# A change to a kernel

A Trainium2 kernel in Tile. Each change is traced through the code before it is run; then its result is given, and at the end why.

## The inputs

From the reference program:

~~~python
kernel_name = 'mk_seq_preln_d2_jaxref_r8_4417a1'
~~~

The reference program's inputs, by name, type and shape:

~~~text
L0_attn_x: float32 [2, 1024, 128]
L0_attn_ln1_g: float32 [2, 128]
L0_attn_ln1_b: float32 [2, 128]
L0_attn_ln2_g: float32 [2, 128]
L0_attn_ln2_b: float32 [2, 128]
L0_attn_wq: float32 [2, 128, 128]
L0_attn_bq: float32 [2, 128]
L0_attn_wk: float32 [2, 128, 128]
L0_attn_bk: float32 [2, 128]
L0_attn_wv: float32 [2, 128, 128]
L0_attn_bv: float32 [2, 128]
L0_attn_wo: float32 [2, 128, 128]
L0_attn_w1: float32 [2, 128, 512]
L0_attn_b1: float32 [2, 512]
L0_attn_w2: float32 [2, 512, 128]
L0_ffn_wqkv: float32 [2, 128, 1536]
L0_ffn_q_scale: float32 [2, 64]
L0_ffn_k_scale: float32 [2, 64]
L0_ffn_wo: float32 [2, 512, 128]
L0_ffn_ln_g: float32 [2, 128]
L0_ffn_ln_b: float32 [2, 128]
L0_ffn_w1: float32 [2, 128, 682]
L0_ffn_b1: float32 [2, 682]
L0_ffn_w2: float32 [2, 341, 128]
L0_ffn_b2: float32 [2, 128]
L1_attn_qkv_w: float32 [128, 384]
L1_attn_qkv_b: float32 [384]
L1_attn_rq_w: float32 [128, 32]
L1_attn_rq_b: float32 [32]
L1_attn_rkv_w: float32 [128, 64]
L1_attn_rkv_b: float32 [64]
L1_attn_rout_w: float32 [32, 128]
L1_attn_rout_b: float32 [128]
L1_attn_out_w: float32 [128, 128]
L1_attn_out_b: float32 [128]
L1_attn_gl_w: float32 [8, 1]
L1_attn_gr_w: float32 [8, 1]
L1_ffn_Wr: float32 [128, 64]
L1_ffn_br: float32 [64]
L1_ffn_Wup: float32 [64, 128, 32]
L1_ffn_bup: float32 [64, 32]
L1_ffn_Wgate: float32 [64, 128, 32]
L1_ffn_bgate: float32 [64, 32]
L1_ffn_Wdown: float32 [64, 32, 128]
L1_ffn_bdown: float32 [64, 128]
~~~

## The kernel

This version passes the check below. Parts that the changes do not touch are left out, as marked.

~~~python
import math
from contextlib import ExitStack
import numpy as np
import concourse.bass as bass
import concourse.tile as tile
from concourse import mybir
from concourse._compat import with_exitstack
from concourse.masks import make_identity
F32 = mybir.dt.float32
BF16 = mybir.dt.bfloat16
AF = mybir.ActivationFunctionType
ALU = mybir.AluOpType
AX = mybir.AxisListType
P = 128
D = 128
S = 1024
NB = 2
MT = S // P
NT = NB * MT
NL = 2
# ... lines 21 to 23 left out
_COLS = {}
_ROWS = {}
def _lay(table, entries):
    at = 0
# ... lines 28 to 31 left out
NCOL = _lay(
# ... lines 33 to 40 left out
NROW = _lay(
# ... lines 42 to 49 left out
_SM = {}
# ... lines 51 to 54 left out
class K:
    def col(self, name, i=0, n=P):
        at, _ = _COLS[name]
        return self.cols[:n, at + i : at + i + 1]
    def row(self, name, i=0, n=None):
        at, size = _ROWS[name]
        return self.rows[:, at + i : at + i + (n or size)]
    def sm(self, name, i=0, n=1):
        at, _ = _SM[name]
        return self.small_c[:, at + i : at + i + n]
    def big(self):
        return self.ps_big.tile([P, 1024], F32, tag="big", name=self.name("big"))
    def tr(self):
        return self.ps_tr.tile([P, 512], F32, tag="tr", name=self.name("tr"))
    def mm(self):
        return self.ps_mm.tile([P, 512], F32, tag="mm", name=self.name("mm"))
    def name(self, base):
        self.n += 1
        return f"{base}{self.n}"
def layer_norm(k, pool, src, dst, n):
    nc = k.nc
    st = pool.tile([P, n, 6], F32, tag="ln_st", name=k.name("ln_st"))
    mv = pool.tile([P, n, 2], F32, tag="ln_mv", name=k.name("ln_mv"))
    rs = pool.tile([P, n], F32, tag="ln_rs", name=k.name("ln_rs"))
    for i in range(n):
        nc.vector.bn_stats(st[:, i, :], src[:, i, :])
        nc.vector.bn_aggr(mv[:, i, :], st[:, i, :])
    nc.scalar.activation(rs, mv[:, :, 1], AF.Sqrt, bias=k.eps)
    nc.vector.reciprocal(rs, rs)
    for i in range(n):
        nc.vector.tensor_scalar(
            dst[:, i, :], src[:, i, :], mv[:, i, 0:1], rs[:, i : i + 1], ALU.subtract, ALU.mult
        )
def to_features(k, src, dst, n, g=None, b=None):
    nc = k.nc
    for j in range(0, n, 4):
        ps = k.tr()
        for i in range(4):
            nc.tensor.transpose(ps[:, i * P : (i + 1) * P], src[:, j + i, :], k.ident)
        cut = dst[:, j * P : (j + 4) * P]
        if g is None:
            nc.scalar.copy(cut, ps)
        else:
            nc.scalar.activation(cut, ps, AF.Identity, bias=b, scale=g)
# ... lines 99 to 113 left out
def norm_tiles(k, pool, src, dst, n):
    nc = k.nc
    st = pool.tile([P, n, 6], F32, tag="ln_st", name=k.name("ln_st"))
    mv = pool.tile([P, n, 2], F32, tag="ln_mv", name=k.name("ln_mv"))
    rs = pool.tile([P, n], F32, tag="ln_rs", name=k.name("ln_rs"))
    for i in range(n):
        nc.vector.bn_stats(st[:, i, :], src[:, i, :])
        nc.vector.bn_aggr(mv[:, i, :], st[:, i, :])
    nc.gpsimd.tensor_scalar(rs, mv[:, :, 1], 1e-5, None, ALU.add)
    nc.gpsimd.tensor_tensor(rs, rs, k.mhalf[:, :n], ALU.pow)
    mn = pool.tile([P, n], F32, tag="ln_mn", name=k.name("ln_mn"))
    nc.gpsimd.tensor_scalar(mn, mv[:, :, 0], -1.0, None, ALU.mult)
    for i in range(n):
        nc.gpsimd.tensor_scalar(
            dst[:, i, :], src[:, i, :], mn[:, i : i + 1], rs[:, i : i + 1], ALU.add, ALU.mult
        )
# ... lines 130 to 137 left out
class BlockA:
    def __init__(self, k, es):
        nc = k.nc
        self.k = k
        self.p1 = es.enter_context(k.tc.tile_pool(name="a1", bufs=1))
        self.p2 = es.enter_context(k.tc.tile_pool(name="a2", bufs=2))
        self.p3 = es.enter_context(k.tc.tile_pool(name="a3", bufs=3))
        p1 = self.p1
        self.b1s = p1.tile([P, 8], F32, name="b1s")
        at = _COLS["a_b1"][0]
        nc.vector.tensor_scalar(self.b1s, k.cols[:, at : at + 8], 0.851, None, ALU.mult)
        self.bks = p1.tile([P, 2], F32, name="bks")
        at = _COLS["a_bk"][0]
        nc.vector.tensor_scalar(self.bks, k.cols[:, at : at + 2], 0.125, None, ALU.mult)
        self.last = lambda: None
        self.q, self.kk, self.v = [], [], []
        for b in range(NB):
            self.q.append(p1.tile([P, S], F32, name=f"q{b}"))
            self.kk.append(p1.tile([P, S], F32, name=f"kk{b}"))
            self.v.append(p1.tile([P, MT, D], F32, name=f"v{b}"))
    def x(self, b):
        return self.k.xi[:, b * MT : (b + 1) * MT]
    def features(self, b, g, bias):
        k = self.k
        x = self.x(b)
        xn = self.p2.tile([P, MT, D], F32, tag="xn", name=k.name("xn"))
        hT = self.p2.tile([P, S], F32, tag="hT", name=k.name("hT"))
        def half(j):
# ... lines 166 to 169 left out
    def prep(self, l, b):
        k, nc = self.k, self.k.nc
        hT, steps = self.features(b, k.col("a_g1", l), k.col("a_b1n", l))
        q, kk, v = self.q[b], self.kk[b], self.v[b]
        bv = k.row("a_bv", l * D, D)[:, None, :].to_broadcast([P, 4, D])
        def keys(j):
            cut = slice(j * 512, (j + 1) * 512)
# ... lines 177 to 181 left out
        def queries(j):
            cut = slice(j * 512, (j + 1) * 512)
# ... lines 184 to 202 left out
    def core(self, l, b, st):
        k, nc = self.k, self.k.nc
        q, kk, v = self.q[b], self.kk[b], self.v[b]
        def score(qt):
            s = k.ps_a.tile([P, 2, S], F32, tag="s", name=k.name("s"))
            for j in range(2):
                for h in range(2):
                    rows = slice(h * 64, (h + 1) * 64)
                    cut = slice(j * 512, (j + 1) * 512)
# ... lines 212 to 226 left out
        def value(qt):
# ... lines 228 to 244 left out
            cut = slice(qt % 4 * P, qt % 4 * P + P)
# ... lines 246 to 251 left out
        def project(g):
# ... lines 253 to 256 left out
            for t in range(4):
                for h in range(2):
                    rows = slice(h * 64, (h + 1) * 64)
# ... lines 260 to 263 left out
            rs = self.p3.tile([P, 2, 4], F32, tag="rs", name=k.name("rs"))
# ... lines 265 to 279 left out
    def mlp(self, l, b):
# ... lines 281 to 283 left out
        hid = self.p1.tile([P, 4, S], F32, tag="hid", name=k.name("hid"))
        def up(c, j):
            i = l * 4 + c
            cut = slice(j * 512, (j + 1) * 512)
            ps = k.mm()
            nc.tensor.matmul(
                ps, k.a_w1[:, l, c * P : (c + 1) * P], hT[:, cut], start=True, stop=True
            )
            sg = self.p2.tile([P, 512], F32, tag="sg", name=k.name("sg"))
            k.table_user = nc.scalar.activation(
                sg, ps, AF.Tanh, bias=self.b1s[:, i : i + 1], scale=0.851
            ).ins
            nc.gpsimd.tensor_scalar(sg, sg, 0.5, 0.5, ALU.mult, ALU.add)
            nc.vector.scalar_tensor_tensor(
                hid[:, c, cut], ps, k.col("a_b1", i), sg, ALU.add, ALU.mult
            )
        def down(j):
            ps = k.tr()
            for i in range(4):
                m = j * 4 + i
                for c in range(4):
                    nc.tensor.matmul(
                        ps[:, i * D : (i + 1) * D], hid[:, c, m * P : (m + 1) * P],
                        k.a_w2[:, l, c, :], start=(c == 0), stop=(c == 3),
                    )
            add_tiles(k, x[:, j * 4 : j * 4 + 4], ps)
# ... lines 310 to 316 left out
def stage_a(k, later):
    nc = k.nc
    with ExitStack() as es:
# ... lines 320 to 324 left out
        units = [(l, b, {}) for l in range(NL) for b in range(NB)]
        first(0)
        l, b, st = units[0]
# ... lines 328 to 331 left out
        for i, (l, b, st) in enumerate(units):
# ... lines 333 to 338 left out
        for b in range(NB):
            cut = slice(b * MT, (b + 1) * MT)
# ... lines 341 to 355 left out
class BlockB:
    def __init__(self, k, es):
        nc = k.nc
        self.k = k
        self.p1 = es.enter_context(k.tc.tile_pool(name="b1", bufs=1))
        self.p2 = es.enter_context(k.tc.tile_pool(name="b2", bufs=2))
        self.p3 = es.enter_context(k.tc.tile_pool(name="b3", bufs=3))
        self.since, self.last = [k.table_user], None
        self.v = [[self.p1.tile([P, 8, 65], F32, name=f"v{b}{i}") for i in range(3)] for b in range(NB)]
        self.vs = [[self.p1.tile([P, 8, 65], F32, name=f"vs{b}{i}") for i in range(2)] for b in range(NB)]
        for b in range(NB):
            for t in self.v[b]:
                nc.gpsimd.memset(t[:, :, 64:], 1.0)
        self.tabs = {}
        self.preload()
# ... lines 371 to 384 left out
    def tables(self, l):
# ... lines 386 to 389 left out
        for i, n in enumerate(("b_qks", "b_qksr")):
            dst = self.p2.tile([P, MT, 2, 64], F32, tag=f"tab{i}", name=k.name("tab"))
            for j in range(2):
                sc = k.row(n, (l * 2 + j) * 64, 64)[:, None, :].to_broadcast([P, MT, 64])
# ... lines 394 to 397 left out
    def prep(self, l, b, j, st):
# ... lines 399 to 405 left out
        ps = k.tr()
        for i in range(4):
            nc.tensor.transpose(ps[:, i * P : (i + 1) * P], self.x(b)[:, j * 4 + i, :], k.ident)
        for e in range(2):
            rows = slice(e * 64, e * 64 + 64)
            nc.scalar.copy(st["hT"][rows, j * 512 + e : j * 512 + e + 512], ps[rows])
    def project(self, l, b, m, st):
# ... lines 413 to 416 left out
        for j in range(2):
            cut = slice(j * 512, (j + 1) * 512)
# ... lines 419 to 454 left out
        flat = raw.rearrange("p h d -> p (h d)")
        nc.gpsimd.tensor_tensor(flat, flat, t2.rearrange("p j h d -> p (j h d)"), ALU.add)
        st["flat", m] = flat
    def score(self, l, b, m, st):
        k, nc = self.k, self.k.nc
        flat = st.pop(("flat", m))
        qT = self.p2.tile([P, 4, P], F32, tag="qT", name=k.name("qT"))
        kT = self.p2.tile([P, 4, 192], F32, tag=f"kT{b}", name=k.name("kT"))
# ... lines 463 to 465 left out
            nc.gpsimd.tensor_copy(kT[:, :, :64], st["kT"][:, :, 128:])
        for j in range(2):
            ps = k.tr()
            for c in range(4):
                at = j * 512 + c * P
# ... lines 471 to 478 left out
        for c in range(4):
            for w in range(2):
                for e in range(2):
                    rows = slice(e * 64, (e + 1) * 64)
# ... lines 483 to 487 left out
        nc.vector.tensor_reduce(nm, s4, AX.X, ALU.max, negate=True)
# ... lines 489 to 493 left out
        flat = pr.rearrange("p h t -> p (h t)")
# ... lines 495 to 521 left out
        ps = k.tr()
# ... lines 523 to 526 left out
        ps = k.mm()
# ... lines 528 to 533 left out
    def mlp(self, l, b, j, st):
        k, nc = self.k, self.k.nc
        x = self.x(b)
        t = slice(j * 4, j * 4 + 4)
        ps = k.tr()[:, :256].rearrange("p (i d) -> p i d", d=64)
# ... lines 539 to 549 left out
        nc.scalar.copy(xs[:, :, 64:], ps)
        norm_tiles(k, self.p3, xs, xs, 4)
        h2 = self.p2.tile([P, 512], F32, tag="h2", name=k.name("h2"))
        to_features(k, xs, h2, 4, k.col("b_g", l), k.col("b_b", l))
        b2 = k.row("b_b2", l * D, D)[:, None, :].to_broadcast([P, 4, D])
        nc.gpsimd.tensor_tensor(x[:, t], x[:, t], b2, ALU.add)
        hid = self.p1.tile([P, 3, 512], F32, tag="hid", name=k.name("hid"))
        gelus = []
        for c, (c0, cw) in enumerate(CH):
            ag = (k.mm(), k.tr())
# ... lines 560 to 565 left out
            ins = nc.scalar.activation(
                gl[:cw], ag[1][:cw], AF.Gelu, bias=k.col("b_b1g", l * 3 + c, cw)
            ).ins
            self.after(ins, [self.last] + self.since)
            gelus.append(ins)
            nc.vector.scalar_tensor_tensor(
                hid[:cw, c, :], ag[0][:cw], k.col("b_b1a", l * 3 + c, cw), gl[:cw], ALU.add, ALU.mult
# ... lines 573 to 575 left out
        ps = k.mm()
        for i in range(4):
            for c, (c0, cw) in enumerate(CH):
                nc.tensor.matmul(
                    ps[:, i * D : (i + 1) * D], hid[:cw, c, i * P : (i + 1) * P], k.b_w2[:cw, l, c, :],
# ... lines 581 to 583 left out
    def ticks(self, b):
        k, nc = self.k, self.k.nc
        sts = [{}, {}]
        n = NL * MT
        out = []
        for g in range(n + 4):
            def tick(g=g):
                for at, group in ((g - 2, self.mix), (g - 1, self.score), (g, self.project)):
                    if 0 <= at < n:
                        group(at // MT, b, at % MT, sts[at // MT])
                at = g - 3
                if at >= 0 and at % 4 == 3:
                    l, j = at // MT, at % MT // 4
# ... lines 597 to 599 left out
                    else:
                        cut = slice(b * MT + j * 4, b * MT + j * 4 + 4)
                        nc.gpsimd.tensor_tensor(k.xo[:, cut], k.xo[:, cut], k.xi[:, cut], ALU.add)
            out.append(tick)
        return [lambda j=j: self.prep(0, b, j, sts[0]) for j in range(2)], out
def stage_b(k):
    with ExitStack() as es:
        bl = BlockB(k, es)
        (p0, t0), (p1, t1) = bl.ticks(0), bl.ticks(1)
        for f in p0 + p1:
            f()
        lag = 2
        for i in range(len(t0) + lag):
            if i < len(t0):
                t0[i]()
            if i >= lag:
                t1[i - lag]()
def load_c(k, w, I):
    nc = k.nc
    k.c_qkv = w.tile([P, 384], F32, name="c_qkv")
    k.c_rq = w.tile([P, 32], F32, name="c_rq")
    k.c_rkv = w.tile([P, 64], F32, name="c_rkv")
    k.c_rout = w.tile([32, D], F32, name="c_rout")
    k.c_out = w.tile([P, D], F32, name="c_out")
    nc.sync.dma_start(k.c_qkv, I["L1_attn_qkv_w"])
    nc.sync.dma_start(k.c_rq, I["L1_attn_rq_w"])
# ... lines 626 to 645 stand in the diff
        self.p6 = es.enter_context(k.tc.tile_pool(name="c6", bufs=5))
    def steps(self, b):
        st = {}
        out = [lambda j=j: self.prep(b, j, st) for j in range(2)]
        out.append(lambda: self.latent_keys(b, st))
        last = None
        for m in range(MT):
            for slot in range(4):
                def both(m=m, slot=slot, last=last):
                    if last:
                        self.turn(b, *last, st)
                    self.score(b, m, slot, st)
                out.append(both)
                last = (m, slot)
            def end(m=m, last=last):
                self.turn(b, *last, st)
                self.values(b, m, st)
            out.append(end)
            last = None
            if m % 2:
# ... lines 666 to 671 stand in the diff
        t = slice(b * MT + j * 4, b * MT + j * 4 + 4)
# ... lines 673 to 679 stand in the diff
            st["local"], st["remote"] = new([P, MT, D], "local"), new([P, MT, D], "remote")
        x = k.xo[:, t]
        xn = self.p2.tile([P, 4, D], F32, tag="xn", name=k.name("xn"))
        norm_tiles(k, self.p3, x, xn, 4)
        nc.gpsimd.tensor_tensor(x, x, k.row("c_out")[:, None, :].to_broadcast([P, 4, D]), ALU.add)
        xT = st["xT"]
        to_features(k, xn, xT[:, cut], 4)
        for dst, wt, n, bias in (
            (st["qT"], k.c_qkv[:, :D], P, k.col("c_bq")),
            (st["kT"], k.c_qkv[:, D : 2 * D], P, k.col("c_bk")),
            (st["rqT"], k.c_rq, 32, k.col("c_rq", 0, 32)),
        ):
            ps = k.mm()
            nc.tensor.matmul(ps[:n], wt, xT[:, cut], start=True, stop=True)
            nc.scalar.activation(dst[:, cut], ps[:n], AF.Identity, bias=bias)
        ps = k.mm()
        for i in range(4):
            m = j * 4 + i
            nc.tensor.matmul(
                ps[:, i * D : (i + 1) * D], xT[:, m * P : (m + 1) * P], k.c_qkv[:, 2 * D :],
                start=True, stop=True,
            )
        for i in range(4):
            nc.vector.tensor_tensor(
                st["v"][:, j * 4 + i, :144].rearrange("p (h d) -> p h d", d=9)[:, :, :8],
                ps[:, i * D : (i + 1) * D].rearrange("p (h d) -> p h d", d=8),
                k.row("c_bv").rearrange("p (h d) -> p h d", d=8), ALU.add,
            )
    def latent_keys(self, b, st):
        k, nc = self.k, self.k.nc
        pooled = self.p2.tile([P, 2, 64], F32, tag="pooled", name=k.name("pooled"))
        nc.vector.tensor_reduce(
            pooled[:, 0, :], st["xT"].rearrange("p (c t) -> p c t", t=16), AX.X, ALU.add
# ... lines 713 to 715 left out
        ps = k.mm()
        nc.tensor.matmul(ps[:32, :64], k.c_rkv[:, :32], pooled[:, 0, :], start=True, stop=True)
        rk = self.p2.tile([32, 64], F32, tag="rk", name=k.name("rk"))
        nc.scalar.activation(rk, ps[:32, :64], AF.Identity, bias=k.col("c_rk", 0, 32))
        rkd = self.p2.tile([32, 4, 64], F32, tag="rkd", name=k.name("rkd"))
        for h in range(4):
            nc.vector.tensor_scalar(rkd[:, h, :], rk, k.sm("hm4", h)[:32], None, ALU.mult)
        ps = k.mm()
# ... lines 724 to 729 left out
        rb = k.row("c_rv").rearrange("p (c e d) -> p c e d", c=2, e=2)
        for e in range(2):
            rows = slice(e * 64, (e + 1) * 64)
            nc.vector.memset(rvd[rows, :, e, 8:], 1.0)
            nc.vector.tensor_tensor(
                rvd[rows, :, e, :8], rv[rows, :, e, :], rb[rows, :, e, :], ALU.add
            )
        st["rkd"], st["rvd"] = rkd, rvd
    def score(self, b, m, slot, st):
        k, nc = self.k, self.k.nc
        half, ip = slot // 2, slot % 2
        w = P if m == 0 else 2 * P
        lo = max(m - 1, 0)
        if slot == 0:
            qm = self.p2.tile([P, 4, P], F32, tag="qm", name=k.name("qm"))
            nc.gpsimd.tensor_tensor(
                qm, st["qT"][:, None, m * P : (m + 1) * P].to_broadcast([P, 4, P]),
                k.sm("hm4", 0, 4)[:, :, None].to_broadcast([P, 4, P]), ALU.mult,
            )
            st["qm"] = qm
        s = k.big().rearrange("p (g i t) -> p g i t", g=2, t=256)
# ... lines 751 to 753 left out
        for i in range(2):
            for g in range(2):
                rows = slice((2 * half + g) * 32, (2 * half + g) * 32 + 32)
                nc.tensor.matmul(
                    s[:, g, i, :w], st["qm"][rows, 2 * ip + i, :],
                    st["kT"][rows, lo * P : lo * P + w], start=False, stop=(i == 1),
# ... lines 760 to 762 left out
        nc.vector.tensor_reduce(nm, s, AX.X, ALU.max, negate=True)
        pr = self.p3.tile([P, 4, 256], F32, tag="pr", name=k.name("pr"))
        nc.vector.tensor_tensor(
            pr[:, :, :w], s, nm[:, :, None].to_broadcast([P, 4, w]), ALU.add
        )
        nc.scalar.activation(pr[:, :, :w], pr[:, :, :w], AF.Exp, scale=self.SCALE)
        st["pr", slot] = pr
    def turn(self, b, m, slot, st):
        k, nc = self.k, self.k.nc
        pr = st.pop(("pr", slot))
        nk = 1 if m == 0 else 2
        pT = self.p6.tile([P, 2, 4, P], F32, tag="pT", name=k.name("pT"))
        for t in range(nk):
            ps = k.tr()
            for c in range(4):
                nc.tensor.transpose(
                    ps[:, c * P : (c + 1) * P], pr[:, c, t * P : (t + 1) * P], k.ident
                )
            nc.scalar.copy(pT[:, t].rearrange("p c q -> p (c q)"), ps)
        st["pT", slot] = pT
    def values(self, b, m, st):
# ... lines 784 to 786 left out
        o = k.mm()
# ... lines 788 to 798 left out
        nc.scalar.copy(oT, o)
        ps = k.tr()
        for slot in range(4):
            cut = slice(slot * P, (slot + 1) * P)
            nc.tensor.transpose(ps[:, cut], oT[:, cut], k.ident)
        t3 = ps.rearrange("p (h r) -> p h r", r=32)
        sums = self.p3.tile([P, 16], F32, tag="sums", name=k.name("sums"))
        nc.vector.reciprocal(sums, t3[:, :, 8])
        if m == 0:
            nc.vector.tensor_scalar(sums, sums, k.sm("r1"), None, ALU.mult)
        nc.vector.tensor_tensor(
            st["local"][:, m, :].rearrange("p (h d) -> p h d", d=8), t3[:, :, :8],
            sums[:, :, None].to_broadcast([P, 16, 8]), ALU.mult,
        )
    def latent(self, b, m, st):
        k, nc = self.k, self.k.nc
        s = k.mm()
        for u in range(2):
            cut = s[:, u * 256 : (u + 1) * 256]
            nc.tensor.matmul(cut, k.identb, k.mask_l[:, m + u, :], start=True, stop=False)
            nc.tensor.matmul(
                cut, st["rqT"][:, (m + u) * P : (m + u + 1) * P],
# ... lines 821 to 824 left out
        nc.vector.tensor_reduce(nm, s, AX.X, ALU.max, negate=True)
        pr = self.p2.tile([P, 8, 64], F32, tag="prl", name=k.name("prl"))
        nc.vector.tensor_tensor(pr, s, nm[:, :, None].to_broadcast([P, 8, 64]), ALU.add)
        flat = pr.rearrange("p h t -> p (h t)")
        nc.scalar.activation(flat, flat, AF.Exp, scale=self.SCALE)
        ps = k.tr()
        for c in range(4):
            nc.tensor.transpose(ps[:, c * P : (c + 1) * P], flat[:, c * P : (c + 1) * P], k.ident)
        pT = self.p2.tile([P, 512], F32, tag="pTl", name=k.name("pTl"))
        nc.scalar.copy(pT, ps)
        o = k.mm()
# ... lines 836 to 842 left out
        nc.vector.reciprocal(sums, o[:, :, 8])
        if m == 0:
            nc.vector.tensor_scalar(sums[:, :4], sums[:, :4], k.sm("r16"), None, ALU.mult)
        lat = self.p2.tile([P, 64], F32, tag="lat", name=k.name("lat"))
        nc.vector.tensor_tensor(
            lat.rearrange("p (h d) -> p h d", d=8), o[:, :, :8],
            sums[:, :, None].to_broadcast([P, 8, 8]), ALU.mult,
        )
        lt = k.tr()
        for u in range(2):
            nc.tensor.transpose(lt[:32, u * P : (u + 1) * P], lat[:, u * 32 : u * 32 + 32], k.ident)
        latT = self.p2.tile([32, 256], F32, tag="latT", name=k.name("latT"))
        nc.scalar.copy(latT, lt[:32, :256])
        ps = k.mm()
        for u in range(2):
            nc.tensor.matmul(
                ps[:, u * D : (u + 1) * D], latT[:, u * P : (u + 1) * P], k.c_rout,
                start=True, stop=True,
            )
        nc.vector.tensor_tensor(
            st["remote"][:, m : m + 2, :], ps[:, :256].rearrange("p (i d) -> p i d", d=D),
            k.row("c_rout")[:, None, :].to_broadcast([P, 2, D]), ALU.add,
        )
    def gate(self, b, j, st):
        k, nc = self.k, self.k.nc
        t = slice(j * 4, j * 4 + 4)
# ... lines 869 to 875 stand in the diff
            )
            nc.vector.tensor_reduce(gs[:, i, :], pw, AX.X, ALU.add)
        g = gs[:, 0, :]
        nc.vector.tensor_tensor(g, g, gs[:, 1, :], ALU.add)
        nc.scalar.activation(g, g, AF.Tanh, scale=0.5)
        nc.gpsimd.tensor_scalar(g, g, 0.5, 0.5, ALU.mult, ALU.add)
        nc.gpsimd.tensor_tensor(local, local, remote, ALU.subtract)
        l3 = local.rearrange("p m (h d) -> p (m h) d", d=8)
        nc.gpsimd.tensor_tensor(l3, l3, g[:, :, None].to_broadcast([P, 64, 8]), ALU.mult)
        nc.gpsimd.tensor_tensor(local, local, remote, ALU.add)
        mT = self.p2.tile([P, 512], F32, tag="mT", name=k.name("mT"))
        to_features(k, local, mT, 4)
        ps = k.mm()
        for i in range(4):
            nc.tensor.matmul(
                ps[:, i * D : (i + 1) * D], mT[:, i * P : (i + 1) * P], k.c_out, start=True, stop=True
            )
        add_tiles(k, k.xo[:, b * MT + j * 4 : b * MT + j * 4 + 4], ps)
def load_d(k, w, I):
    nc = k.nc
    k.d_wr = w.tile([P, 64], F32, name="d_wr")
    k.d_up = w.tile([P, 2048], F32, name="d_up")
    k.d_gate = w.tile([P, 2048], F32, name="d_gate")
    k.d_down = w.tile([P, 16, D], F32, name="d_down")
    k.d_bdown = w.tile([P, 2, D], F32, name="d_bdown")
    nc.scalar.dma_start(k.d_wr, I["L1_ffn_Wr"])
    nc.scalar.dma_start(k.d_up, I["L1_ffn_Wup"])
    nc.scalar.dma_start(k.d_gate, I["L1_ffn_Wgate"])
    nc.scalar.dma_start(k.d_down, I["L1_ffn_Wdown"].rearrange("(c p) o -> p c o", p=P))
    nc.gpsimd.memset(k.d_bdown, 0.0)
    for h in range(2):
        nc.scalar.dma_start(k.d_bdown[h * 64 : (h + 1) * 64, h, :], I["L1_ffn_bdown"])
    k.d_sel = w.tile([P, 8, P], F32, name="d_sel")
    nc.scalar.dma_start(k.d_sel.rearrange("p c r -> p (c r)"), I["c_sel"])
    k.d_one = w.tile([P, 1], F32, name="d_one")
    nc.gpsimd.memset(k.d_one, 1.0)
def sort_pass(k, src, dst, kk, j, flip):
    nc = k.nc
    s, d = (t.rearrange("p (b h i) -> p b h i", h=2, i=j) for t in (src, dst))
# ... lines 915 to 1048 stand in the diff
    za, zb = zb, za
    j = 512
    while j >= 64:
        sort_pass(k, za, zb, 1024, j, False)
        za, zb = zb, za
        j //= 2
    nc.vector.tensor_scalar(zb, za, k.sm("sgn"), None, ALU.mult)
    z3 = zb.rearrange("p (c t) -> p c t", t=64)
    gs = new([P, 16], "gs")
    gm = new([P, 16], "gm")
    nc.vector.tensor_reduce(gs, z3, AX.X, ALU.add)
    every = new([P, 2048], "every")
    for j in range(4):
        ps = k.tr()
        for i in range(4):
            c = j * 4 + i
            nc.tensor.transpose(ps[:, i * P : (i + 1) * P], gs[:, c : c + 1].to_broadcast([P, P]), k.ident)
        nc.scalar.copy(every[:, j * 512 : (j + 1) * 512], ps)
    nc.vector.tensor_reduce(gm, z3, AX.X, ALU.min)
    junk = zab.rearrange("p a t -> p (a t)")
    n = new([P, 1], "n")
    above = new([P, 1], "above")
    piv = new([P, 1], "piv")
    pick = new([P, 16], "pick")
    step = 8
    nc.vector.memset(n, 8.0)
    for step in (8, 4, 2, 1, 0):
        nc.vector.scalar_tensor_tensor(
            pick, k.sm("lrank", 0, 16), n, gs, ALU.is_equal, ALU.mult, accum_out=piv
        )
        nc.vector.tensor_scalar(junk, every, piv, None, ALU.is_gt, ALU.add, accum_out=above)
        if step:
            nxt = step // 2 if step > 1 else 1
            nc.vector.tensor_scalar(above, above, 511.5, float(step), ALU.is_gt, ALU.mult)
            nc.vector.scalar_tensor_tensor(n, n, float(nxt), above, ALU.add, ALU.subtract)
        else:
            nc.vector.tensor_scalar(above, above, 511.5, None, ALU.is_gt)
            nc.vector.tensor_tensor(n, n, above, ALU.subtract)
    low = new([P, 1], "low")
    nc.vector.scalar_tensor_tensor(
        pick, k.sm("lrank", 0, 16), n, gs, ALU.is_equal, ALU.mult, accum_out=piv
# ... lines 1090 to 1092 left out
    ps = k.tr()
    nc.tensor.transpose(ps[:, :P], piv.to_broadcast([P, P]), k.ident)
    nc.vector.tensor_reduce(low, ps[:, :P], AX.X, ALU.min)
    gt = new([P, 16], "gt")
    eq = new([P, 16], "eq")
    cnt = new([P, 2], "cnt")
    one = new([P, 16], "one")
    nc.vector.memset(one, 1.0)
    nc.vector.tensor_scalar(gt, gs, low, None, ALU.is_gt, ALU.add, accum_out=cnt[:, 0:1])
    nc.vector.tensor_scalar(eq, gs, low, None, ALU.is_equal, ALU.add, accum_out=cnt[:, 1:2])
    ps = k.mm()
# ... lines 1104 to 1106 left out
    cs = new([P, 34], "cs")
    nc.vector.tensor_copy(cs, ps[:, :34])
    inc = new([P, 16], "inc")
    nc.vector.tensor_tensor_scan(inc, one, cs[:, 18:34], 0.0, ALU.mult, ALU.add)
    nc.vector.scalar_tensor_tensor(inc, inc, k.sm("sgn"), cs[:, 2:18], ALU.mult, ALU.add)
    nc.vector.scalar_tensor_tensor(inc, cs[:, 18:34], k.sm("h0n"), inc, ALU.mult, ALU.add)
    tot = new([P, 2], "tot")
    nc.vector.tensor_scalar(tot[:, 0:1], cs[:, 1:2], k.sm("h1"), None, ALU.mult)
    nc.vector.tensor_scalar(inc, inc, tot[:, 0:1], None, ALU.add)
    nc.vector.tensor_scalar(tot[:, 1:2], cs[:, 0:1], -1.0, 512.0, ALU.mult, ALU.add)
    nc.vector.scalar_tensor_tensor(eq, inc, tot[:, 1:2], eq, ALU.is_le, ALU.mult)
    nc.vector.scalar_tensor_tensor(gt, gt, 1.0, eq, ALU.mult, ALU.add, accum_out=cnt[:, 0:1])
    ps = k.mm()
    nc.tensor.matmul(ps[:, :1], k.mat["pair"], cnt[:, 0:1], start=True, stop=True)
    num = new([P, 1], "num")
    nc.vector.tensor_copy(num, ps[:, :1])
    thr = new([P, 1], "thr")
    nc.vector.scalar_tensor_tensor(
        eq, k.sm("rank", 0, 16), num, gm, ALU.is_equal, ALU.mult, accum_out=thr
    )
    ps = k.tr()
    nc.tensor.transpose(ps[:, :P], thr.to_broadcast([P, P]), k.ident)
    none = new([P, 1], "none")
    nc.vector.tensor_scalar(none, num, 0.0, 9.0, ALU.is_equal, ALU.mult)
    v = new([P, 1], "v")
    both = new([P, P], "both")
# ... lines 1133 to 1136 left out
    gtt, eqt, cum = zab[:, 0, :], zab[:, 1, :], every[:, :S]
    ones_s = every[:, S:]
    nc.vector.tensor_scalar(gtt, sT, v, None, ALU.is_gt, ALU.add, accum_out=cnt[:, 0:1])
    nc.vector.tensor_scalar(eqt, sT, v, None, ALU.is_equal, ALU.add, accum_out=cnt[:, 1:2])
    ps = k.mm()
    nc.tensor.matmul(ps[:, 0:1], k.mat["pair"], cnt[:, 0:1], start=True, stop=True)
    nc.tensor.matmul(ps[:, 1:2], k.mat["prev"], cnt[:, 1:2], start=True, stop=True)
    got = new([P, 2], "got")
# ... lines 1145 to 1147 left out
    room = new([P, 1], "room")
    nc.vector.scalar_tensor_tensor(room, num, 64.0, got[:, 0:1], ALU.mult, ALU.subtract)
    nc.vector.tensor_tensor(room, room, got[:, 1:2], ALU.subtract)
    nc.vector.scalar_tensor_tensor(eqt, cum, room, eqt, ALU.is_le, ALU.mult)
    nc.vector.tensor_tensor(gtt, gtt, eqt, ALU.add)
    nc.vector.tensor_tensor(sT, sT, gtt, ALU.mult)
    return sT
def setup(k, ctx, tc, I):
    nc = tc.nc
    k.nc, k.tc, k.n = nc, tc, 0
    k.wpool = ctx.enter_context(tc.tile_pool(name="w", bufs=1))
    k.ps_tr = ctx.enter_context(tc.tile_pool(name="ps_tr", bufs=2, space=bass.MemoryType.PSUM))
# ... lines 1160 to 1166 stand in the diff
    k.cols = w.tile([P, NCOL], F32, name="cols")
    nc.scalar.dma_start(k.cols, I["cols"])
    k.rows = w.tile([P, NROW], F32, name="rows")
    nc.scalar.dma_start(k.rows, I["rows"].partition_broadcast(P))
    k.ident = w.tile([P, P], F32, name="ident")
    make_identity(nc, k.ident)
    k.identb = w.tile([P, P], BF16, name="identb")
    nc.vector.tensor_copy(k.identb, k.ident)
    k.eps = w.tile([P, 1], F32, name="eps")
    nc.gpsimd.memset(k.eps, 1e-5)
    k.mhalf = w.tile([P, 2 * MT], F32, name="mhalf")
    nc.gpsimd.memset(k.mhalf, -0.5)
def constants(k, tmp, I):
    nc = k.nc
    w = k.wpool
    k.small_c = w.tile([P, NSM], F32, name="small_c")
    nc.sync.dma_start(k.small_c, I["c_small"])
    mats = w.tile([P, len(MATS), P], F32, name="mats")
    nc.sync.dma_start(mats, I["c_mats"].rearrange("n k m -> k n m"))
# ... lines 1186 to 1193 stand in the diff
    def masks():
        at = 0
        for t, n, rep in ((k.mask_b, P, 4), (k.mask_b0, P, 4), (k.mask_c, 256, 2), (k.mask_c0, P, 2)):
            dst = t if len(t.shape) == 3 else t.rearrange("p (r n) -> p r n", n=n)
            nc.gpsimd.tensor_copy(dst, mk[:, None, at : at + n].to_broadcast([P, rep, n]))
            at += n
        src = mk[:, at : at + 512].rearrange("p (m t) -> p m t", t=64)
        dst = k.mask_l.rearrange("p m (h t) -> p m h t", t=64)
        for h in range(4):
            nc.gpsimd.tensor_copy(dst[:, :, h, :], src)
    return masks
@with_exitstack
def tile_kernel(ctx: ExitStack, tc: tile.TileContext, I, out):
    k = K()
    setup(k, ctx, tc, I)
    with tc.tile_pool(name="wb", bufs=1) as wb:
        with tc.tile_pool(name="wa", bufs=1) as wa:
# ... lines 1211 to 1216 stand in the diff
        stage_b(k)
# ... lines 1218 to 1225 stand in the diff
    rad = ((f(1.0) + np.arange(S, dtype=f))[:, None] * freqs * f(math.pi)).astype(np.float64)
    cos, sin = np.cos(rad).astype(f), np.sin(rad).astype(f)
    sinu_s, sinu_c = np.tile(cos, (1, 2)), np.tile(sin, (1, 2))
    sign = np.where(np.arange(32) % 2 == 0, f(-1.0), f(1.0))
    rot = np.ones((2, 64, S), f)
    rot[:, :32, :] = (sinu_c + sign * sinu_s).T[None]
    rot = rot.reshape(P, S)
    half = np.arange(0, 64, 2, dtype=f)
    inv = (f(1.0) / np.power(f(10000.0), half / f(64.0))).astype(f)
    t = np.arange(S, dtype=f)
    fr = (t[:, None] * inv[None, :]).astype(np.float64)
    base = (half + f(0.4 * 64)) / f(1.4 * 64)
    power = (t - f(S // 2)) / f(32.0)
    sc = np.power(base[None, :], power[:, None]).astype(f)
    cos, sin = np.cos(fr).astype(f), np.sin(fr).astype(f)
    tab = np.empty((S, 4, 64), f)
    for j, a, b in ((0, cos * sc, sin * sc), (1, cos / sc, sin / sc)):
# ... lines 1243 to 1262 left out
    tile_i = np.arange(MT)[None, :, None]
# ... lines 1264 to 1281 left out
def layout(inputs):
    f = np.float32
    g = {n: np.asarray(v) for n, v in inputs.items()}
    def col(a):
        c = np.zeros((P, a.shape[0]), f)
        c[: a.shape[1]] = a.T
        return c
# ... lines 1289 to 1298 left out
    cols = {
# ... lines 1300 to 1306 left out
        "d_bup": g["L1_ffn_bup"].reshape(16, P), "d_bgate": g["L1_ffn_bgate"].reshape(16, P),
    }
    qks = np.stack([g["L0_ffn_q_scale"], g["L0_ffn_k_scale"]], 1)
    rows = {
# ... lines 1311 to 1313 left out
        "d_br": g["L1_ffn_br"],
# ... lines 1315 to 1347 left out
~~~

## The check

Each version is built for the chip and then run in the instruction-level simulator with its race detector on. The run must end, and the outputs must be finite and agree with the reference within bounds. A version can fail by a data race, a semaphore race, a deadlock, NaN or inf, wrong values, a read of memory that it has not written, or a refusal by the build. The simulator fills memory that was never written with NaN and refuses most reads of bytes that still belong to an earlier tile. Tile gives a tile its slot at its first write; tiles of one tag take their slots in the order in which the code first writes them, while other ready work may be reordered; a deadlock over slots is found when the kernel is built. The race detector takes semaphore waits and drains, with what follows from them, as order. Queue order serves between TensorE's matmuls and transposes, except in the row-tile case below; on another engine it does not order a compute instruction's write after an earlier compute instruction's read, whatever the distance. It also counts as data races, when nothing orders them, two engines on one PSUM bank and 32-partition quadrant, reads included; two matmuls from different row tiles of one tiling mode into one bank and quadrant; and two Pool instructions in which different Q7 cores both read or both write the same 16 partitions, the cores being counted from each operand's start partition. A wait on an engine's compute instruction covers its earlier compute instructions. Most reads of SBUF or PSUM bytes last written under another tensor's name are refused, padding included.

## Change 1, to the kernel above

~~~diff
--- before.py
+++ after.py
@@ -626,20 +626,23 @@
     nc.sync.dma_start(k.c_rkv, I["L1_attn_rkv_w"])
     nc.sync.dma_start(k.c_rout, I["L1_attn_rout_w"])
     nc.sync.dma_start(k.c_out, I["L1_attn_out_w"])
-def stage_c(k):
+def stage_c(k, front):
     with ExitStack() as es:
-        bl = BlockC(k, es)
+        bl = BlockC(k, es, front)
         t0, t1 = bl.steps(0), bl.steps(1)
         lag = 14
-        for i in range(len(t0) + lag):
+        for i in range(len(t1) + lag):
             if i < len(t0):
                 t0[i]()
             if i >= lag:
                 t1[i - lag]()
+            for f in front.todo[:2]:
+                f()
+            del front.todo[:2]
 class BlockC:
     SCALE = 1.0 / math.sqrt(8.0)
-    def __init__(self, k, es):
-        self.k = k
+    def __init__(self, k, es, front):
+        self.k, self.front = k, front
         self.p1 = es.enter_context(k.tc.tile_pool(name="c1", bufs=1))
         self.p2 = es.enter_context(k.tc.tile_pool(name="c2", bufs=2))
         self.p3 = es.enter_context(k.tc.tile_pool(name="c3", bufs=3))
@@ -666,6 +669,9 @@
                 out.append(lambda m=m: self.latent(b, m - 1, st))
             if m % 4 == 3:
                 out.append(lambda m=m: self.gate(b, m // 4, st))
+                out.append(lambda m=m: self.front.tiles(b, m // 4))
+                if b == NB - 1:
+                    out.append(lambda m=m: self.front.turn(m // 4))
         return out
     def prep(self, b, j, st):
         k, nc = self.k, self.k.nc
@@ -673,7 +679,8 @@
         cut = slice(j * 512, (j + 1) * 512)
         new = lambda shape, name: self.p2.tile(shape, F32, tag=name, name=k.name(name))
         if j == 0:
-            st["xT"], st["qT"], st["kT"] = new([P, S], "xT"), new([P, S], "qT"), new([P, S], "kT")
+            st["xT"] = self.p1.tile([P, S], F32, tag="xT", name=k.name("xT"))
+            st["qT"], st["kT"] = new([P, S], "qT"), new([P, S], "kT")
             st["rqT"] = new([32, S], "rqT")
             st["v"] = new([P, MT, 168], "v")
             nc.gpsimd.memset(st["v"], 1.0)
@@ -869,7 +876,7 @@
         local, remote = st["local"][:, t], st["remote"][:, t]
         gs = self.p2.tile([P, 2, 64], F32, tag="gs", name=k.name("gs"))
         for i, (a, wn) in enumerate(((local, "c_gl"), (remote, "c_gr"))):
-            pw = self.p2.tile([P, 64, 8], F32, tag="pw", name=k.name("pw"))
+            pw = self.p1.tile([P, 64, 8], F32, tag="pw", name=k.name("pw"))
             nc.gpsimd.tensor_tensor(
                 pw, a.rearrange("p m (h d) -> p (m h) d", d=8),
                 k.row(wn)[:, None, :].to_broadcast([P, 64, 8]), ALU.mult,
@@ -915,134 +922,156 @@
     far = s[:, :, 1, ::-1] if flip else s[:, :, 1, :]
     nc.vector.tensor_tensor(d[:, :, 0, :], s[:, :, 0, :], far, ALU.max)
     nc.vector.tensor_tensor(d[:, :, 1, :], s[:, :, 0, :], far, ALU.min)
-def stage_d(k, out):
+class Front:
+    def __init__(self, k, w):
+        self.k, self.w, self.todo = k, w, []
+        self.xT = w.tile([P, NB * S], F32, name="xTd")
+        self.sc = w.tile([P, MT, 2, 64], F32, name="sc")
+        self.sT = w.tile([P, S], F32, name="r_sT")
+        self.zab = w.tile([P, 2, S], F32, name="r_zab")
+    def tiles(self, b, j):
+        k, nc, w = self.k, self.k.nc, self.w
+        t = slice(b * MT + j * 4, b * MT + j * 4 + 4)
+        xn = w.tile([P, 4, D], F32, tag="xnd", name=k.name("xn"))
+        norm_tiles(k, w, k.xo[:, t], xn, 4)
+        cut = self.xT[:, b * S + j * 512 : b * S + (j + 1) * 512]
+        to_features(k, xn, cut, 4)
+        ps = k.mm()
+        for i in range(4):
+            nc.tensor.matmul(
+                ps[:, i * 64 : i * 64 + 64], cut[:, i * P : (i + 1) * P], k.d_wr, start=True, stop=True
+            )
+        br = k.row("d_br")[:, None, :].to_broadcast([P, 4, 64])
+        sc = self.sc[:, j * 4 : j * 4 + 4, b, :]
+        red = w.tile([P, 4], F32, tag="red", name=k.name("red"))
+        wide = red[:, :, None].to_broadcast([P, 4, 64])
+        nc.vector.tensor_tensor(sc, ps[:, :256].rearrange("p (m e) -> p m e", e=64), br, ALU.add)
+        nc.vector.tensor_reduce(red, sc, AX.X, ALU.max)
+        nc.vector.tensor_tensor(sc, sc, wide, ALU.subtract)
+        nc.scalar.activation(sc, sc, AF.Exp)
+        nc.vector.tensor_reduce(red, sc, AX.X, ALU.add)
+        nc.vector.reciprocal(red, red)
+        nc.vector.tensor_tensor(sc, sc, wide, ALU.mult)
+    def turn(self, j):
+        k, nc = self.k, self.k.nc
+        ps = k.tr()
+        for i in range(4):
+            nc.tensor.transpose(
+                ps[:, i * P : (i + 1) * P], self.sc[:, j * 4 + i].rearrange("p h e -> p (h e)"), k.ident
+            )
+        cut = slice(j * 512, (j + 1) * 512)
+        nc.scalar.copy(self.sT[:, cut], ps)
+        za, zb = self.zab[:, 0, cut], self.zab[:, 1, cut]
+        nc.vector.tensor_scalar(za, ps, k.sm("sgn"), None, ALU.mult)
+        kk = 2
+        while kk <= 512:
+            d = kk // 2
+            while d >= 1:
+                self.todo.append(
+                    lambda za=za, zb=zb, kk=kk, d=d: sort_pass(k, za, zb, kk, d, d == kk // 2)
+                )
+                za, zb = zb, za
+                d //= 2
+            kk *= 2
+def stage_d(k, out, front):
     nc = k.nc
     with ExitStack() as es:
         p1 = es.enter_context(k.tc.tile_pool(name="d1", bufs=1))
         p2 = es.enter_context(k.tc.tile_pool(name="d2", bufs=2))
-        ph = es.enter_context(k.tc.tile_pool(name="dh", bufs=21))
-        xT = p1.tile([P, NB * S], F32, name="xT")
-        sc = p1.tile([P, MT, 2, 64], F32, name="sc")
-        br = k.row("d_br")[:, None, :].to_broadcast([P, MT, 64])
-        for b in range(NB):
-            xn = p2.tile([P, MT, D], F32, tag="xn", bufs=1, name=k.name("xn"))
-            layer_norm(k, p2, k.xo[:, b * MT : (b + 1) * MT], xn, MT)
-            to_features(k, xn, xT[:, b * S : (b + 1) * S], MT)
+        slots = 28
+        ph = es.enter_context(k.tc.tile_pool(name="dh", bufs=slots))
+        xT = front.xT
+        fs = route(k, p1, front)
+        hid = {}
+        def up(tp, h, c):
+            cut = slice((tp + 2 * h) * 512, (tp + 2 * h + 1) * 512)
+            hd = hid[tp, h, c] = ph.tile([P, 2, 512], F32, tag="hid", name=k.name("hid"))
+            ua = k.big()
+            for e in range(2):
+                rows = slice((c + 8 * e) * P, (c + 8 * e + 1) * P)
+                ps = ua[:, e * 512 : (e + 1) * 512]
+                nc.tensor.matmul(ps, k.d_up[:, rows], xT[:, cut], start=True, stop=True)
+                nc.scalar.activation(hd[:, e, :], ps, AF.Silu, bias=k.col("d_bup", c + 8 * e))
+        def gate(tp, h, c):
+            cut = slice((tp + 2 * h) * 512, (tp + 2 * h + 1) * 512)
+            hd = hid[tp, h, c]
+            ga = k.big()
+            for e in range(2):
+                rows = slice((c + 8 * e) * P, (c + 8 * e + 1) * P)
+                ps = ga[:, e * 512 : (e + 1) * 512]
+                nc.tensor.matmul(ps, k.d_gate[:, rows], xT[:, cut], start=True, stop=True)
+                nc.vector.scalar_tensor_tensor(
+                    hd[:, e, :], ps, k.col("d_bgate", c + 8 * e), hd[:, e, :], ALU.add, ALU.mult
+                )
+        def weigh(tp, h, c):
+            hd = hid[tp, h, c].rearrange("p e t -> p (e t)")
+            fb = k.big()
+            for e in range(2):
+                rows = slice(h * 64 + e * 32, h * 64 + e * 32 + 32)
+                nc.tensor.matmul(
+                    fb[:, e * 512 : (e + 1) * 512], k.d_sel[rows, c, :],
+                    fs[rows, tp * 512 : (tp + 1) * 512], start=True, stop=True,
+                )
+            nc.vector.tensor_tensor(hd, hd, fb, ALU.mult)
+        def down(tp, h):
+            t = tp + 2 * h
+            at = tp * 512
+            half = slice(h * 64, h * 64 + 64)
             ps = k.mm()
-            for m in range(MT):
-                at = b * S + m * P
+            for i in range(4):
+                cols = slice(i * P, (i + 1) * P)
+                for c in range(16):
+                    nc.tensor.matmul(
+                        ps[:, cols], hid[tp, h, c % 8][:, c // 8, cols], k.d_down[:, c, :],
+                        start=(c == 0), stop=False,
+                    )
                 nc.tensor.matmul(
-                    ps[:, m * 64 : m * 64 + 64], xT[:, at : at + P], k.d_wr, start=True, stop=True
+                    ps[:, cols], fs[:, at + i * P : at + (i + 1) * P], k.d_bdown[:, h, :],
+                    start=False, stop=True,
                 )
-            nc.vector.tensor_tensor(
-                sc[:, :, b, :], ps.rearrange("p (m e) -> p m e", e=64), br, ALU.add
-            )
-        fs = route(k, p1, sc)
-        for tp in range(2):
-            hid = {}
+            tot = k.tr()
+            for i in range(4):
+                nc.tensor.matmul(
+                    tot[:, i : i + 1], fs[half, at + i * P : at + (i + 1) * P], k.d_one[half, :],
+                    start=True, stop=True,
+                )
+            rs = p2.tile([P, 4], F32, tag="rs", name=k.name("rs"))
+            nc.vector.tensor_scalar(rs, tot[:, :4], 1e-6, None, ALU.add)
+            nc.vector.reciprocal(rs, rs)
+            x = k.xo[:, t * 4 : t * 4 + 4]
+            for i in range(4):
+                nc.vector.scalar_tensor_tensor(
+                    x[:, i, :], ps[:, i * P : (i + 1) * P], rs[:, i : i + 1], x[:, i, :],
+                    ALU.mult, ALU.add,
+                )
+            nc.sync.dma_start(out[t * 512 : (t + 1) * 512, :].rearrange("(i p) d -> p i d", p=P), x)
+        parts = [(tp, h) for tp in range(2) for h in range(NB)]
+        units = [(tp, h, c) for tp, h in parts for c in range(8)]
+        for u in units[:slots]:
+            up(*u)
+        for u in units[:slots]:
+            gate(*u)
+        for tp, h in parts:
             for c in range(8):
-                for h in range(2):
-                    t = tp + 2 * h
-                    cut = slice(t * 512, (t + 1) * 512)
-                    hd = ph.tile([P, 2, 512], F32, tag="hid", name=k.name("hid"))
-                    hid[h, c] = hd
-                    ua = k.big()
-                    for e in range(2):
-                        rows = slice((c + 8 * e) * P, (c + 8 * e + 1) * P)
-                        up = ua[:, e * 512 : (e + 1) * 512]
-                        nc.tensor.matmul(up, k.d_up[:, rows], xT[:, cut], start=True, stop=True)
-                        nc.scalar.activation(hd[:, e, :], up, AF.Silu, bias=k.col("d_bup", c + 8 * e))
-            for c in range(8):
-                for h in range(2):
-                    t = tp + 2 * h
-                    cut = slice(t * 512, (t + 1) * 512)
-                    hd = hid[h, c]
-                    ga = k.big()
-                    for e in range(2):
-                        rows = slice((c + 8 * e) * P, (c + 8 * e + 1) * P)
-                        g = ga[:, e * 512 : (e + 1) * 512]
-                        bias = k.col("d_bgate", c + 8 * e)
-                        nc.tensor.matmul(g, k.d_gate[:, rows], xT[:, cut], start=True, stop=True)
-                        if tp == 0 or (2 * c + e) % 3 == 0:
-                            nc.vector.scalar_tensor_tensor(
-                                hd[:, e, :], g, bias, hd[:, e, :], ALU.add, ALU.mult
-                            )
-                        else:
-                            gt = p2.tile([P, 512], F32, tag="gate", name=k.name("gate"))
-                            nc.scalar.activation(gt, g, AF.Identity, bias=bias)
-                            nc.gpsimd.tensor_tensor(hd[:, e, :], hd[:, e, :], gt, ALU.mult)
-            for c in range(8):
-                for h in range(2):
-                    hd = hid[h, c]
-                    fb = k.big()
-                    for e in range(2):
-                        rows = slice(h * 64 + e * 32, h * 64 + e * 32 + 32)
-                        nc.tensor.matmul(
-                            fb[:, e * 512 : (e + 1) * 512], k.d_sel[rows, c, :],
-                            fs[rows, tp * 512 : (tp + 1) * 512], start=True, stop=True,
-                        )
-                    nc.vector.tensor_tensor(hd.rearrange("p e t -> p (e t)"), hd.rearrange("p e t -> p (e t)"), fb, ALU.mult)
-            for h in range(2):
-                t = tp + 2 * h
-                at = tp * 512
-                half = slice(h * 64, h * 64 + 64)
-                ps = k.mm()
-                for i in range(4):
-                    cols = slice(i * P, (i + 1) * P)
-                    for c in range(16):
-                        nc.tensor.matmul(
-                            ps[:, cols], hid[h, c % 8][:, c // 8, cols], k.d_down[:, c, :],
-                            start=(c == 0), stop=False,
-                        )
-                    nc.tensor.matmul(
-                        ps[:, cols], fs[:, at + i * P : at + (i + 1) * P], k.d_bdown[:, h, :],
-                        start=False, stop=True,
-                    )
-                tot = k.tr()
-                for i in range(4):
-                    nc.tensor.matmul(
-                        tot[:, i : i + 1], fs[half, at + i * P : at + (i + 1) * P], k.d_one[half, :],
-                        start=True, stop=True,
-                    )
-                rs = p2.tile([P, 4], F32, tag="rs", name=k.name("rs"))
-                nc.vector.tensor_scalar(rs, tot[:, :4], 1e-6, None, ALU.add)
-                nc.vector.reciprocal(rs, rs)
-                x = k.xo[:, t * 4 : t * 4 + 4]
-                for i in range(4):
-                    nc.vector.scalar_tensor_tensor(
-                        x[:, i, :], ps[:, i * P : (i + 1) * P], rs[:, i : i + 1], x[:, i, :],
-                        ALU.mult, ALU.add,
-                    )
-                nc.sync.dma_start(out[t * 512 : (t + 1) * 512, :].rearrange("(i p) d -> p i d", p=P), x)
-def route(k, p1, sc):
+                weigh(tp, h, c)
+            down(tp, h)
+            if (tp, h) == parts[0]:
+                for u in units[slots:]:
+                    up(*u)
+                for u in units[slots:]:
+                    gate(*u)
+def route(k, p1, front):
     nc = k.nc
     new = lambda shape, name: p1.tile(shape, F32, name=f"r_{name}")
-    flat = sc.rearrange("p m h e -> p (m h) e")
-    red = new([P, NT], "red")
-    nc.vector.tensor_reduce(red, flat, AX.X, ALU.max)
-    nc.vector.tensor_tensor(flat, flat, red[:, :, None].to_broadcast([P, NT, 64]), ALU.subtract)
-    nc.scalar.activation(flat, flat, AF.Exp)
-    nc.vector.tensor_reduce(red, flat, AX.X, ALU.add)
-    nc.vector.reciprocal(red, red)
-    nc.vector.tensor_tensor(flat, flat, red[:, :, None].to_broadcast([P, NT, 64]), ALU.mult)
-    sT = new([P, S], "sT")
-    zab = new([P, 2, S], "zab")
-    za, zb = zab[:, 0, :], zab[:, 1, :]
-    for j in range(2):
-        ps = k.tr()
-        for i in range(4):
-            nc.tensor.transpose(ps[:, i * P : (i + 1) * P], sc[:, j * 4 + i].rearrange("p h e -> p (h e)"), k.ident)
-        cut = slice(j * 512, (j + 1) * 512)
-        nc.scalar.copy(sT[:, cut], ps)
-        nc.vector.tensor_scalar(za[:, cut], ps, k.sm("sgn"), None, ALU.mult)
-    kk = 2
-    while kk <= 1024:
-        j = kk // 2
-        while j >= 1:
-            sort_pass(k, za, zb, kk, j, j == kk // 2)
-            za, zb = zb, za
-            j //= 2
-        kk *= 2
+    sT, zab = front.sT, front.zab
+    for f in front.todo:
+        f()
+    za, zb = zab[:, 1, :], zab[:, 0, :]
+    j = 512
+    while j >= 1:
+        sort_pass(k, za, zb, 1024, j, j == 512)
+        za, zb = zb, za
+        j //= 2
     nc.sync.dma_start(zb[:64, :], za[64:, :])
     nc.scalar.dma_start(zb[64:, :], za[:64, :])
     nc.vector.scalar_tensor_tensor(zb, zb, -1.0, za, ALU.mult, ALU.max)
@@ -1160,7 +1189,6 @@
     k.ps_mm = ctx.enter_context(tc.tile_pool(name="ps_mm", bufs=2, space=bass.MemoryType.PSUM))
     w = k.wpool
     k.xo = w.tile([P, NT, D], F32, name="xo")
-    k.xi = w.tile([P, NT, D], F32, name="xi")
     xv = I["x"].rearrange("(i p) d -> p i d", p=P)
     for b in range(NB):
         nc.sync.dma_start(k.xo[:, b * MT : (b + 1) * MT], xv[:, b * MT : (b + 1) * MT])
@@ -1186,8 +1214,6 @@
     k.mat = {n: mats[:, i, :] for i, n in enumerate(MATS)}
     mk = tmp.tile([P, 1152], F32, name="mk")
     nc.sync.dma_start(mk, I["c_masks"])
-    k.mask_b = w.tile([P, 512], BF16, name="mask_b")
-    k.mask_b0 = w.tile([P, 512], BF16, name="mask_b0")
     k.mask_c = w.tile([P, 2, 256], BF16, name="mask_c")
     k.mask_c0 = w.tile([P, 2, P], BF16, name="mask_c0")
     k.mask_l = w.tile([P, MT, 256], BF16, name="mask_l")
@@ -1211,6 +1237,9 @@
             load_a(k, wa, I)
             masks = constants(k, wa, I)
             load_b(k, wb, I)
+            k.xi = wb.tile([P, NT, D], F32, name="xi")
+            k.mask_b = wb.tile([P, 512], BF16, name="mask_b")
+            k.mask_b0 = wb.tile([P, 512], BF16, name="mask_b0")
             with tc.tile_pool(name="ps_a", bufs=1, space=bass.MemoryType.PSUM) as k.ps_a:
                 stage_a(k, masks)
         k.ps_big = ctx.enter_context(tc.tile_pool(name="ps_big", bufs=2, space=bass.MemoryType.PSUM))
@@ -1218,8 +1247,9 @@
     with tc.tile_pool(name="wcd", bufs=1) as wcd:
         load_c(k, wcd, I)
         load_d(k, wcd, I)
-        stage_c(k)
-        stage_d(k, out)
+        front = Front(k, wcd)
+        stage_c(k, front)
+        stage_d(k, out, front)
 def shape_constants():
     f = np.float32
     freqs = np.power(f(2.0), np.linspace(0.0, math.log2(5.0), 16).astype(f)).astype(f)
~~~

### Trace

**Step 1, the hunks in order.**
- `stage_c`/`BlockC`: take `front`; the loop runs to `len(t1) + lag`; two `front.todo` entries run per trip.
- `steps`: adds `front.tiles(b, m // 4)` after each gate, and for b=1 `front.turn(m // 4)`.
- `prep`: `xT` moves from `p2` (two slots) to `p1` (one).
- `gate`: `pw` moves from `p2` to `p1`.
- `Front`: new tiles `xTd`, `sc`, `r_sT`, `r_zab`, plus tags `xnd`, `red`, `ln_*` in `wcd` (bufs 1); uses `tr` and `mm` banks.
- `stage_d`: 28 `hid` slots instead of 21; up, gate, weigh and down become functions over 32 units; the `gate` tile path goes.
- `route`: keeps only the kk=1024 merge of the first sort.
- `setup`, `constants`, `tile_kernel`: `xi`, `mask_b`, `mask_b0` move from `w` to `wb`.

**Step 2, the step lists.** For b=0 each list has 3 + 8·5 + 4 latents + 2 gates + 2 tiles = 51 entries; b=1 has 53. The loop covers 53 + 14 = 67 trips, so `t1[52]` runs at i=66, while `if i < len(t0)` guards t0. With the old bound, two entries would have been lost; the new bound closes this.

**Step 3, does `turn` read scores not yet written?** `turn(j)` reads `self.sc[:, j * 4 + i]`, both b planes. `tiles(0,0)` stands at index 26 of t0, i=26. `tiles(1,0)` is index 26 of t1, i=40, and `turn(0)` is i=41. For j=1: `tiles(0,1)` at i=50, `tiles(1,1)` at i=65, `turn(1)` at i=66. All 128 columns are written first, through normalisation `nc.vector.tensor_tensor(sc, sc, wide, ALU.mult)`. `wide` is a view made before `red` is written, but its first use follows the max reduction. The second use follows the reciprocal, so the values are right.

**Step 4, does the split sort end in the right buffer?** `turn` queues kk=2..512, that is 1+2+…+9 = 45 passes per 512-column half, with za, zb, kk and d bound as defaults. First pass: half `zab[:,0,cut]` to `zab[:,1,cut]`, d=1, flip true. Middle, kk=16: d=8 flips, then 4, 2, 1 do not. Last, kk=512, d=1: pass 45 is odd, so the result is in `zab[:,1,cut]`. `route` begins with `za, zb = zab[:, 1, :], zab[:, 0, :]` and does j=512 (flip), 256, …, 1: ten passes, result again in plane 1. The old code did 55 passes from plane 0, also ending in plane 1. Blocks within each half never crossed column 512 before kk=1024, so values agree. The following DMAs into `zb` therefore target plane 0 as earlier.

**Step 5, the todo queue.** `turn(0)` queues 45 at i=41; trips 41..65 drain 50 places, so the list is empty before `turn(1)`. At i=66 two of its 45 run, and `for f in front.todo: f()` in `route` runs 43. `del front.todo[:2]` prevents repetition. Every pass is a max and a min on VectorE, with read-after-write through one tile; Tile orders overlaps.

**Step 6, can `xT` with one slot deadlock?** b=0 touches it at steps 0, 1 and 2 (`latent_keys` reduces it). b=1 first writes it at i=14, later in code. The printed later steps read `rqT`, `qT`, `kT`, `v`, not `xT`. Its release therefore depends only on earlier work. `pw` is written, reduced, then rewritten: sequential, no cycle. `xnd`, `red` and `ln_*` follow the same pattern.

**Step 7, does the new phase break the five `pT` slots?** Added entries shift t1 against t0. Old code at i=44: t0 is in m=7 with two live `pT`, t1 ends m=4 with its fourth: six wanted. New code at i=46: t0's third (m=7) meets three of t1's (m=4), six wanted, and t1's fourth makes seven. Could that be a slot deadlock? The old six already needs `values` to free an early `pT` before the fourth is written. The body of `values` is partly left out, so the exact matmul order is unseen. Its `o = k.mm()` is the next `mm` in code order while both blocks are inside a group, so no other `mm` tile stands between. Both `tr` slots can be held by the blocked copies, yet the o matmuls need no `tr`. Nothing printed links the read of slot 0 or 1 to the fourth tile, so two can be freed. No cycle is shown, though this is the tightest slot place.

**Step 8, PSUM.** `ps_tr` 2 banks, `ps_mm` 2, `ps_big` 4: eight, unchanged. `tiles` takes `tr`, then `mm`, columns 0..255, each matmul a complete group, so the shared bank's bit clearing does no harm. In `turn`, ScalarE and VectorE both read `ps`; two engines on one bank must be ordered, as the Trainium skill's page "PSUM — Partial Sum Buffer" says, and Tile serialises the pair within a tensor. `weigh` puts row tiles h·64 and h·64+32 in two different banks of `fb`. `down` keeps one row group per `tot`.

**Step 9, `hid` slots.** Units 0..27 take all 28. `weigh` and `down` for (0,0) free eight, then `units[28:]`, (1,1,4..7), take four. Their `up` and `gate` are emitted before (1,1) is weighed. No unit is read without `up`, and no allocation waits on later code. Token columns `(tp + 2 * h) * 512` match `b * S + j * 512` with b=h, j=tp; `fs` columns and the output rows match too. VectorE now does every gate, with one PSUM tensor input, legal.

**Step 10, moved tiles.** `xi` and the masks are created before `stage_a(k, masks)`; `masks` looks up `k.mask_b` only when called. `stage_b` is still inside `wb`, and printed stages C and D use `xo` and `mask_c`, never `xi`. `setup` printed no write of `xi`. The name resolves before use.

**Step 11, space.** Stage D grows by 28 KiB for `hid`, while `w` loses 10 KiB, the gate tile 4 and `xn` 2; the others merely move. That is about +12 KiB. Stage C gains about 26 KiB of Front, less 10 from `w` and 6 from `xT` and `pw`. The sizes of `rows`, `cols` and several C tiles are left out, so neither total can be formed; both may lie close to the roughly 208 KiB limit. No overflow is shown.

**Step 12, Pool and normalisation.** `norm_tiles(k, w, k.xo[:, t], xn, 4)` reads `xo` after the gate's `add_tiles`, from partition 0 on all operands, so each core keeps its own partitions. `k.mhalf` is 16 wide; n=4. It replaces square root plus reciprocal by the power −0.5, equal within rounding.

**Step 13, weighing.** No fault was followed to a failure. The remaining risks are an SBUF refusal from unseen sizes, then the `pT` phase. The riskiest new access is the merge reading plane 1 of `zab`, closed by `za, zb = zab[:, 1, :], zab[:, 0, :]` after 45 passes. The forecast is a pass.

Verdict before the run: it passes the check (chance of passing: 77 in 100).

### Result

The version passed the check. It also gave the right result on a Trainium2 chip.

## Why change 1 passed

A near version read memory that it had not written, or went out of bounds:

~~~text
RuntimeError: Attempt to read data for sbuf tensor r_zab_7555 (id: 995) accessed memory that's potentially conflicting with
  - v12_3035 (line 364, id: 387)
  - vs00_3036 (line 365, id: 388)
~~~

From that version to this one:

~~~diff
--- before.py
+++ after.py
@@ -632,5 +632,5 @@
         t0, t1 = bl.steps(0), bl.steps(1)
         lag = 14
-        for i in range(len(t0) + lag):
+        for i in range(len(t1) + lag):
             if i < len(t0):
                 t0[i]()
~~~

The version is most exposed at the end of `stage_c`. Block 0's list has 3 + 40 + 4 + 2 + 2 = 51 steps, and block 1's has two more for `front.turn`, so 53. `for i in range(len(t1) + lag)` gives 67 trips, and `t1[i - lag]` reaches `t1[52]`.

The near version's `len(t0) + lag` gives 65 trips and stops at `t1[50]`, the last gate. `tiles(1, 1)` at index 51 and `turn(1)` at index 52 never run. Only `turn(1)` fills columns 512 to 1023 of `zab[:, 0]` and queues the 45 passes that leave that half sorted in `zab[:, 1]`. `route` then merges from `zab[:, 1, :]`, whose second half still holds bytes of `BlockB` tiles. The message names `r_zab` against `v12` and `vs00`, which are such tiles. It does not name the reading instruction; likely it is the first merge pass, `j = 512`.

With all 53 steps, 45 passes (odd) end in plane 1, where `za, zb = zab[:, 1, :], zab[:, 0, :]` starts, and `for f in front.todo` in `route` runs the 43 passes still queued.

The deciding rule is the check's: most reads of SBUF or PSUM bytes last written under another tensor's name are refused, and a VectorE merge pass over `zab` is such a read. The earlier kernel's two lists were equally long, and its `route` wrote all of `zab` itself.

The trace in hindsight. The forecast was right. Step 2 decided it: 51 and 53 entries, 67 trips, `t1[52]` at i=66, and two entries lost under the old bound. Steps 3 to 5 carry this to the data: `turn(1)` at i=66, 45 passes, two drained in that trip and 43 in `route`. No step's conclusion is false. Two details are not in the printed lines: step 6 lists `v` among what the printed later steps read, and step 10 says that printed stage C uses `mask_c`. No read of `v` after `prep` is printed, and the mask that the printed stage C reads is `k.mask_l`. Step 7 rested on the left-out body of `values`, and step 11 on left-out tile sizes; the pass settles that the `pT` slots do not deadlock and that the space suffices in this build. Step 6 relied on printed uses of `xT` only, with parts of `values` and `latent` unseen; no deadlock came of it.

To carry over. When a change appends steps to only one of two interleaved lists driven by one loop, recompute the trip count as the larger of the two lists' lengths, each plus its own lag, and name the buffers that the last steps alone write.
